# A change to a kernel

A Trainium2 kernel in raw Bass. Each change is traced through the code before it is run; then its result is given, and at the end why.

## The inputs

From the reference program:

~~~python
kernel_name = 'mk_decoder_postln_d1_seqx_r8_ad8b84'
~~~

The reference program's inputs, by name, type and shape:

~~~text
x: float32 [4, 256, 256]
itok_BxS_13_99985: int32 [4, 256]
ctx_2048: float32 [4, 256, 256]
L0_attn_q_a_w: float32 [192, 256]
L0_attn_q_a_ln_w: float32 [192]
L0_attn_q_b_w: float32 [3072, 192]
L0_attn_kv_a_w: float32 [128, 256]
L0_attn_kv_a_ln_w: float32 [64]
L0_attn_kv_b_w: float32 [4096, 64]
L0_attn_o_w: float32 [256, 2048]
L0_ffn_w_gate: float32 [16, 256]
L0_ffn_wg: float32 [16, 256, 176]
L0_ffn_wu: float32 [16, 256, 176]
L0_ffn_wd: float32 [16, 176, 256]
L0_ffn_sg: float32 [256, 352]
L0_ffn_su: float32 [256, 352]
L0_ffn_sd: float32 [352, 256]
~~~

## The kernel

This version passes the check below. Parts that the changes do not touch are left out, as marked.

~~~python
from contextlib import ExitStack
import concourse.bass as bass
from concourse import mybir
ALU = mybir.AluOpType
ACT = mybir.ActivationFunctionType
AX = mybir.AxisListType.X
F32 = mybir.dt.float32
F16 = mybir.dt.float16
BF16 = mybir.dt.bfloat16
I32 = mybir.dt.int32
U32 = mybir.dt.uint32
P = 128
BATCH, SEQ, D = 4, 256, 256
TOKENS = BATCH * SEQ
TILES = TOKENS // P
TPB = SEQ // P
DC = D // P
HEADS, NOPE, ROPE, VD = 16, 128, 64, 128
QHD = NOPE + ROPE
SCALE = float(QHD) ** -0.5
QR, KR = 192, 64
QC = QR // 2
HD = KR + ROPE
QG = 4
GROUPS = HEADS // QG
CTX = 4
CTX_STEP = 12500 // CTX
EXPERTS, TOPK, INNER = 16, 4, 176
HALF = INNER // 2
SHARED = 2
# ... lines 31 to 34 left out
SLOT_TILES = (TOKENS * TOPK + EXPERTS * (P - 1)) // P
BLOCKS = (EXPERTS - 1) * TILES + SLOT_TILES
def decoder_layer(nc, xT, x, ids, wqkvT, qlnw, kvlnw, qnope, qpeT, kvb, woT, cosT, sinT, ctxT,
                  wgateT, wgu, wd, out):
    x2_dram = nc.dram_tensor("x2_dram", (TOKENS, D), F32, kind="Internal").ap()
    table = nc.dram_tensor("table", (BLOCKS * P, 2), U32, kind="Internal").ap()
    y_dram = nc.dram_tensor("y_dram", (TOKENS * TOPK + BLOCKS * P, D), F32, kind="Internal").ap()
    with ExitStack() as ctx:
        def sb(name, shape, dt=F32):
            return ctx.enter_context(nc.sbuf_tensor(name, shape, dt))
        def sem(name):
            return ctx.enter_context(nc.semaphore(name))
        bank = [ctx.enter_context(nc.psum_tensor(f"bank{i}", [P, 512], F32)) for i in range(8)]
        ident = sb("ident", [P, P])
# ... lines 49 to 54 left out
        before = sb("before", [P, EXPERTS, EXPERTS])
# ... lines 56 to 60 left out
        w_qkv = sb("w_qkv", [P, DC, QR + KR + ROPE])
# ... lines 62 to 68 left out
        area = sb("area", [P, (EXPERTS + SHARED) * 2 * D])
        w_down = area[0:HALF, :].rearrange("p (e c d) -> p e c d", e=EXPERTS + SHARED, c=2)
        raw_q = area[:, 0:HEADS * QR].rearrange("p (h r) -> p h r", h=HEADS)
        raw_kv = area[:, HEADS * QR:HEADS * (QR + 2 * KR)].rearrange("p (h t r) -> p h t r", h=HEADS, t=2)
        raw_o = area[:, HEADS * (QR + 2 * KR):HEADS * (QR + 2 * KR + D)].rearrange("p (h d) -> p h d", h=HEADS)
        x_t = sb("x_t", [P, DC, SEQ])
        rows = sb("rows", [P, TILES, D])
# ... lines 76 to 79 left out
        qn = sb("qn", [P, TPB, QR])
        kv_row = sb("kv_row", [P, TPB, HD])
# ... lines 82 to 84 left out
        k_t = sb("k_t", [P, SEQ])
        q_row_mem = sb("q_row_mem", [P, TPB * HEADS * HD])
        q_t_mem = sb("q_t_mem", [P, HEADS * SEQ])
        o_row_mem = sb("o_row_mem", [P, TPB * HEADS * KR])
        probs_mem = sb("probs_mem", [P, 3 * 3 * P])
        def carve(mem, parts):
            at, views = 0, []
            for width, pattern, sizes in parts:
                views.append(mem[:, at:at + width].rearrange(pattern, **sizes))
                at += width
            return views
        q_row, = carve(q_row_mem, [(TPB * HEADS * HD, "p (j h d) -> p j h d", dict(j=TPB, h=HEADS))])
        act_junk, k_cos, k_sin = carve(q_row_mem, [
# ... lines 98 to 100 left out
        o_row, = carve(o_row_mem, [(TPB * HEADS * KR, "p (j o) -> p j o", dict(j=TPB))])
        probs, = carve(probs_mem, [(9 * P, "p (r k) -> p r k", dict(r=3))])
        o_t, = carve(probs_mem, [(HEADS // 2 * P, "p (c t) -> p c t", dict(c=HEADS // 2))])
        pair = "p (r d) -> p r d", dict(r=2)
# ... lines 105 to 116 stand in the diff
            (YR * D, "p (r d) -> p r d", dict(r=YR)), (DC * P, "p (c t) -> p c t", dict(c=DC))])
        e_act_t = e_act_t[0:HALF]
# ... lines 119 to 125 left out
        turned = sb("turned", [P, TPB, DC, P])
# ... lines 127 to 159 left out
        weight = sb("weight", [P, TILES, TOPK])
        table_init = q_t_mem[:, 0:4 * P].bitcast(U32).rearrange("p (a n o) -> p a n o", a=2, o=2)
        idx = sb("idx", [P, IR, 2], U32)
        in_xt = sem("in_xt")
        in_wqkv = sem("in_wqkv")
# ... lines 165 to 171 stand in the diff
        in_ids = sem("in_ids")
        in_wctx = sem("in_wctx")
# ... lines 174 to 188 left out
        krope_done = sem("krope_done")
# ... lines 190 to 192 left out
        fturn_done = sem("fturn_done")
        fevac_done = sem("fevac_done")
# ... lines 195 to 206 left out
        exp_done = sem("exp_done")
# ... lines 208 to 255 left out
        s_act_done = sem("s_act_done")
        s_turn_done = sem("s_turn_done")
        s_actt_done = sem("s_actt_done")
        s_down_done = sem("s_down_done")
        s_sum_done = sem("s_sum_done")
# ... lines 261 to 268 left out
        e_xt_done = sem("e_xt_done")
        e_gu_done = sem("e_gu_done")
        e_silu_done = sem("e_silu_done")
        e_act_done = sem("e_act_done")
        e_aturn_done = sem("e_aturn_done")
        e_actt_done = sem("e_actt_done")
        e_down_done = sem("e_down_done")
        e_y_done = sem("e_y_done")
        mix_weight_made = sem("mix_weight_made")
        mix_done = sem("mix_done")
        mix_sum_done = sem("mix_sum_done")
        r3_stat = sem("r3_stat")
        r3_mom = sem("r3_mom")
# ... lines 282 to 293 stand in the diff
                    if step and 0 <= h - behind < HEADS:
                        yield step, b, h - behind
                yield from (step for at, step in tail if at == h)
# ... lines 297 to 304 stand in the diff
        def back_and_front(b):
            q, t = qproj_order(b + 1)
            yield from (("fturn", b + 1, 0), ("oturn", b, (0, 1)), ("oproj", b, 0),
                        ("oturn", b, (1, 0)), ("oturn", b, (1, 1)), ("fturn", b + 1, 1), q[0], ("oproj", b, 1),
# ... lines 309 to 313 left out
        def shared_order():
            for n in range(TILES + 1):
                if n == 0:
                    yield "s_turn", 0, 0
                if n < TILES:
                    yield "s_gate_up", 0, n
                    if n + 1 < TILES:
                        yield "s_turn", 0, n + 1
                if n >= 1:
                    yield "s_down", 0, n - 1
                if n < TILES:
                    yield "s_act_turn", 0, n
        def last_back(b):
            back = (("oturn", (0, 1)), 1, ("oproj", 0), ("oturn", (1, 0)), ("oturn", (1, 1)),
# ... lines 328 to 332 left out
            shared = list(shared_order())
            for step in back:
                if isinstance(step, int):
                    yield from shared[:step]
# ... lines 337 to 348 stand in the diff
                    yield from back_and_front(b)
                else:
                    yield from core_order(b, back_tail(b - 1) + [(HEADS + 3, ("oturn", b, (0, 0)))])
                    yield from last_back(b)
            for s in range(SLOT_TILES + 3):
# ... lines 354 to 359 stand in the diff
                if n >= 1:
                    yield "fin", 0, n - 1
        IDX_AHEAD, X_AHEAD = 7, 4
        ORDER = list(order())
        def run(steps):
            for name, b, i in ORDER:
                if name in steps:
                    steps[name](b, i)
        block = ctx.enter_context(nc.Block())
        @block.sync
        def _(sp):
            xt_v = xT.rearrange("(c p) t -> p c t", p=P)
            sp.dma_start(x_t[:, :, :], xt_v[:, :, 0:SEQ]).then_inc(in_xt, 16)
            sp.dma_start(w_qkv[:, :, :], wqkvT.rearrange("(c p) n -> p c n", p=P)).then_inc(in_wqkv, 16)
            sp.dma_start(w_qn[:, :], qlnw.partition_broadcast(P)).then_inc(in_norms, 16)
            sp.dma_start(w_kn[:, :], kvlnw.partition_broadcast(P)).then_inc(in_norms, 16)
# ... lines 376 to 385 stand in the diff
            sp.dma_start(w_ctx[:, :, :], ctxT.rearrange("(c p) n -> p c n", p=P)).then_inc(in_wctx, 16)
            sp.dma_start(w_gate[:, :, :], wgateT.rearrange("(c p) n -> p c n", p=P)).then_inc(in_wgate, 16)
            sp.wait_ge(const_made, 2)
# ... lines 389 to 391 left out
            sp.dma_start(w_gu[:, :, :, :], wgu.rearrange("(c p) e n -> p c e n", p=P)).then_inc(in_wgu, 16)
            sp.wait_ge(absorbed_o, 1)
            sp.dma_start(w_down, wd.rearrange("e (c p) d -> p e c d", p=HALF)).then_inc(in_wdown, 16)
            def next_x(b, h):
                if h == 0 and b + 1 < BATCH:
                    sp.wait_ge(qkv_done, TPB * (b + 1))
                    sp.dma_start(x_t[:, :, :], xt_v[:, :, (b + 1) * SEQ:(b + 2) * SEQ]).then_inc(in_xt, 16)
# ... lines 399 to 405 stand in the diff
                for s in range(IDX_AHEAD):
                    idx_load(s)
            def idx_load(s):
                if s >= SLOT_TILES:
                    return
                if s >= IR:
                    used = s - IR
                    sp.wait_ge(y_stored[used % YR], 16 * (used // YR + 1))
                block_no = sp.value_load(tile_block[0:1, s:s + 1], min_val=0, max_val=BLOCKS - 1)
# ... lines 415 to 440 stand in the diff
        def _(pool):
            def first_constants():
                pool.memset(minus_half[:, :], -0.5).then_inc(eye_made, 1)
                pool.memset(ident[:, :], 0.0).then_inc(eye_made, 1)
# ... lines 445 to 452 left out
            def constants(b, i):
                pool.wait_ge(eye_made, EYES)
                pool.tensor_copy(ident16[:, :], ident[:, :]).then_inc(masks_made, 1)
# ... lines 456 to 494 left out
            def q_rotary(b, jg):
# ... lines 496 to 498 left out
                if i + 1 - TPB * GROUPS > 0:
                    pool.wait_ge(qturn_done, i + 1 - TPB * GROUPS)
                pool.tensor_tensor(q_row[:, j, QG * g:QG * g + QG, KR:HD], q_cos[:, i % 2], q_sin[:, i % 2],
                                   ALU.add).then_inc(qrow_done, 1)
# ... lines 503 to 509 left out
            def route(b, j):
# ... lines 511 to 513 left out
                for k in range(TOPK):
                    pool.indirect_dma_start(out=table, out_offset=bass.IndirectOffsetOnAxis(ap=slot[:, n, k:k + 1], axis=0),
                                            in_=token_pair[:, n, k, :], in_offset=None).then_inc(scattered, 16)
            def gather_x(s):
# ... lines 518 to 525 stand in the diff
                pool.indirect_dma_start(out=xs[:, s % XR, :], out_offset=None, in_=x2_dram,
                                        in_offset=bass.IndirectOffsetOnAxis(ap=idx[:, s % IR, 0:1], axis=0))\
                    .then_inc(xs_in[s % XR], 16)
            def plan(b, i):
                for s in range(X_AHEAD):
                    gather_x(s)
            def e_turn(b, s):
                gather_x(s + X_AHEAD)
            def scatter_y(b, s):
                pool.wait_ge(e_y_done, s + 1)
                pool.indirect_dma_start(out=y_dram, out_offset=bass.IndirectOffsetOnAxis(ap=idx[:, s % IR, 1:2], axis=0),
                                        in_=ys[:, s % YR, :], in_offset=None).then_inc(y_stored[s % YR], 16)
# ... lines 538 to 544 left out
        def _(act):
            def mean_squares(b, j):
                n = TPB * b + j
                act.wait_ge(qkv_done, n + 1)
# ... lines 549 to 555 stand in the diff
                act.wait_ge(fturn_done, n + 1)
                if TPB * GROUPS * b > 0:
# ... lines 558 to 572 stand in the diff
            def q_absorbed(b, jg):
                j, g = jg
                i = GROUPS * (TPB * b + j) + g
                act.wait_ge(qrope_done, i + 1)
                if i + 1 - TPB * GROUPS > 0:
                    act.wait_ge(qturn_done, i + 1 - TPB * GROUPS)
                act.activation(q_row[:, j, QG * g:QG * g + QG, 0:KR], bank[g % 2][:, :].rearrange("p (h d) -> p h d", h=QG)[:, :, 0:KR], ACT.Copy).then_inc(abs_done, 1)
            def q_turned(b, jg):
# ... lines 581 to 587 left out
                act.activation(q_t[:, QG * g:QG * g + QG, j * P:(j + 1) * P], bank[2 + g % 2][:, :].rearrange("p (h t) -> p h t", h=QG), ACT.Copy).then_inc(qt_done, 1)
# ... lines 589 to 637 left out
            def s_gate_up(b, n):
                for s in range(SHARED):
# ... lines 640 to 642 left out
                    act.activation(s_gate[:, s, :], bank[s][:, 0:INNER], ACT.Silu).then_inc(s_silu_done, 1)
            def s_act_turn(b, n):
# ... lines 645 to 647 left out
                act.activation(s_act_t, bank[3][0:HALF, :].rearrange("p (s c t) -> p s c t", s=2, c=2), ACT.Copy).then_inc(s_actt_done, 1)
# ... lines 649 to 653 left out
            def e_turn(b, s):
# ... lines 655 to 657 left out
                act.activation(e_xt[:, s % 2], bank[s % 2][:, 0:D].rearrange("p (c t) -> p c t", c=DC), ACT.Copy).then_inc(e_xt_done, 1)
            def e_gate_up(b, s):
                act.wait_ge(e_gu_done, s + 1)
                if s - 1 > 0:
                    act.wait_ge(e_act_done, s - 1)
                act.activation(e_gate[:, s % 2, :], bank[2 + s % 2][:, 0:INNER], ACT.Silu).then_inc(e_silu_done, 1)
            def e_down(b, s):
                act.wait_ge(e_down_done, s + 1)
# ... lines 666 to 685 stand in the diff
                n = TPB * b + j
# ... lines 687 to 696 stand in the diff
                n = TPB * b + j
                if n == 0:
# ... lines 699 to 701 left out
                if HEADS * b > 0:
                    pe.wait_ge(phi_done, HEADS * b)
# ... lines 704 to 714 stand in the diff
                            mm = pe.matmul(bank[4 + 2 * c + half][0:QC, h * KR:(h + 1) * KR],
                                           raw_q[:, 8 * half + h, c * QC:(c + 1) * QC], raw_kv[:, 8 * half + h, 0, :],
                                           start=True, stop=True)
# ... lines 718 to 723 stand in the diff
                    mm = pe.matmul(bank[4 + h // 4][at:at + KR, (h // 2 % 2) * D:(h // 2 % 2 + 1) * D],
                                   raw_kv[:, h, 1, :], raw_o[:, h, :], start=True, stop=True)
                mm.then_inc(absorbed_o, 1)
            def qproj(b, jg):
                j, g = jg
                n = TPB * b + j
                i = GROUPS * n + g
                pe.wait_ge(fevac_done, 2 * n + 2)
# ... lines 732 to 739 stand in the diff
                    mm = pe.matmul(bank[g % 2][:, :], qn_t[:, c, j * P:(j + 1) * P],
                                   w_q[:, c, QG * g:QG * g + QG, :], start=(c == 0), stop=(c == 1))
                mm.then_inc(qproj_done, 1)
            def qturn(b, jg):
                j, g = jg
                n = TPB * b + j
                i = GROUPS * n + g
# ... lines 747 to 753 stand in the diff
                    mm = pe.transpose(bank[2 + g % 2][:, k * P:(k + 1) * P], q_row[:, j, QG * g + k, :], ident[:, :])
                mm.then_inc(qturn_done, 1)
            def scores(b, h):
                n = HEADS * b + h
                s = bank[h % 3]
                if h == 0:
                    pe.wait_ge(masks_made, MASKS)
                    pe.wait_ge(qt_done, TPB * GROUPS * (b + 1))
                    pe.wait_ge(fevac_done, 2 * TPB * (b + 1))
                else:
                    if 2 * (n - 2) > 0:
                        pe.wait_ge(exp_done, 2 * (n - 2))
# ... lines 766 to 770 left out
            def turn(b, h):
                n = HEADS * b + h
                pe.wait_ge(exp_done, 2 * n + 2)
# ... lines 774 to 782 left out
            def values(b, h):
# ... lines 784 to 791 left out
                for q, blocks in enumerate(((0,), (1, 2))):
                    at = (2 * (h % 2) + q) * (KR + 1)
# ... lines 794 to 798 left out
            def oturn(b, jh):
# ... lines 800 to 806 left out
                for k in range(4):
                    at = (4 * half + k) * P
# ... lines 809 to 870 left out
            def rank(b, j):
# ... lines 872 to 875 left out
                at = D + EXPERTS
# ... lines 877 to 879 left out
            def s_turn(b, n):
                if n == 0:
                    pe.wait_ge(exp_done, 2 * HEADS * BATCH)
                    pe.wait_ge(plo_done, HEADS * BATCH)
                if n > 1:
                    pe.wait_ge(s_actt_done, n - 1)
# ... lines 886 to 888 left out
            def s_gate_up(b, n):
                if n == 0:
                    pe.wait_ge(in_wgu, 16)
# ... lines 892 to 897 stand in the diff
                                       start=(c == 0), stop=(c == DC - 1))
                    mm.then_inc(s_gu_done, 1)
            def s_act_turn(b, n):
                pe.wait_ge(s_act_done, 2 * n + 2)
# ... lines 902 to 906 left out
            def s_down(b, n):
                if n == 0:
                    pe.wait_ge(in_wdown, 16)
# ... lines 910 to 915 stand in the diff
                mm.then_inc(s_down_done, 1)
# ... lines 917 to 920 left out
                    .then_inc(count_done, 1)
# ... lines 922 to 928 stand in the diff
                    mm = pe.transpose(bank[s % 2][:, c * P:(c + 1) * P], xs[:, s % XR, c * P:(c + 1) * P], ident[:, :])
                mm.then_inc(e_turn_done, 1)
            expert_of = {}
            def e_gate_up(b, s):
# ... lines 933 to 939 stand in the diff
                    pe.wait_ge(e_act_done, s - 1)
                for c in range(DC):
# ... lines 942 to 944 left out
            def e_act_turn(b, s):
                pe.wait_ge(e_act_done, s + 1)
                if s - 1 > 0:
                    pe.wait_ge(e_actt_done, s - 1)
# ... lines 949 to 952 left out
            def e_down(b, s):
                pe.wait_ge(e_actt_done, s + 1)
                if s - 1 > 0:
                    pe.wait_ge(e_y_done, s - 1)
                for c in range(2):
                    mm = pe.matmul(bank[6 + s % 2][:, 0:D], e_act_t[:, s % 2, c, :], w_down[:, bass.ds(expert_of[s], 1), c, :],
                                   start=(c == 0), stop=(c == 1))
# ... lines 960 to 972 stand in the diff
                 "turn": turn, "values": values, "oturn": oturn, "oproj": oproj, "x1turn": x1turn, "up": up,
                 "aturn": aturn, "down": down, "x2turn": x2turn, "gate": gate, "rank": rank,
                 "s_turn": s_turn, "s_gate_up": s_gate_up, "s_act_turn": s_act_turn, "s_down": s_down,
                 "count": count_all, "e_turn": e_turn, "e_gate_up": e_gate_up, "e_act_turn": e_act_turn,
# ... lines 977 to 983 stand in the diff
                for e in range(CTX):
                    if e == 0:
                        dve.tensor_scalar(picks[:, :, 0], ids_f[:, :], float(CTX_STEP), None, ALU.is_lt).then_inc(masks_step, 1)
                    elif e == CTX - 1:
                        dve.tensor_scalar(picks[:, :, e], ids_f[:, :], float(e * CTX_STEP), None, ALU.is_ge).then_inc(masks_step, 1)
                    else:
                        dve.wait_ge(masks_step, 2 * e)
                        dve.tensor_scalar(above[:, :], ids_f[:, :], float(e * CTX_STEP), None, ALU.is_ge).then_inc(masks_step, 1)
                        dve.wait_ge(masks_step, 2 * e + 1)
                        dve.scalar_tensor_tensor(out=picks[:, :, e], in0=ids_f[:, :], scalar=float((e + 1) * CTX_STEP),
                                                     in1=above[:, :], op0=ALU.is_lt, op1=ALU.mult).then_inc(masks_step, 1)
            def norm(b, j):
                n = TPB * b + j
                if n == 0:
                    dve.wait_ge(in_norms, 32)
# ... lines 999 to 1005 stand in the diff
                if n - 1 > 0:
                    dve.wait_ge(vlo_done, n - 1)
                dve.scalar_tensor_tensor(out=qn[:, j, :], in0=q[:, 0:QR], scalar=rms[:, 2 * j:2 * j + 1],
# ... lines 1009 to 1015 left out
                dve.tensor_tensor(k_cos[:, j, :], q[:, pe_at:pe_at + ROPE], cos[:, j, :], ALU.mult).then_inc(krope_done, 1)
                for a, c in ((0, half), (half, 0)):
                    dve.tensor_tensor(k_sin[:, j, a:a + half], q[:, pe_at + c:pe_at + c + half],
                                          sin[:, j, a:a + half], ALU.mult).then_inc(krope_done, 1)
                dve.wait_ge(krope_done, 3 * (n + 1))
                dve.tensor_tensor(kv_row[:, j, KR:HD], k_cos[:, j, :], k_sin[:, j, :], ALU.add).then_inc(kv_done, 1)
            def q_rope(b, jg):
# ... lines 1023 to 1035 left out
            def maxima(b, h):
# ... lines 1037 to 1043 left out
            def probs_lo(b, h):
# ... lines 1045 to 1050 left out
            def head_out(b, h):
# ... lines 1052 to 1054 left out
                pair = n // 2
# ... lines 1056 to 1124 left out
            def gate(b, j):
# ... lines 1126 to 1140 left out
                with nc.allow_low_precision(reason="sums of at most 8 ones are exact"):
                    dve.tensor_reduce(chosen[:, n, :], onehot[:, j].rearrange("p k e -> p e k"), AX, ALU.add).then_inc(chosen_done, 1)
                    dve.wait_ge(chosen_done, n + 1)
                    dve.tensor_tensor(seen[:, n + 1, :], seen[:, n, :], chosen[:, n, :], ALU.add).then_inc(seen_done, 1)
            def rank(b, j):
                n = TPB * b + j
                dve.wait_ge(rank_done, n + 1)
                at = D + EXPERTS
                dve.tensor_tensor(place[:, n, :], bank[4 + j][:, at:at + EXPERTS], region[:, :], ALU.add).then_inc(place_done, 1)
                dve.wait_ge(place_done, n + 1)
                dve.tensor_tensor(placed[:, j], onehot[:, j],
                                      place[:, n, :].unsqueeze(1).broadcast_to([P, TOPK, EXPERTS]), ALU.mult).then_inc(placed_done, 1)
                dve.wait_ge(placed_done, n + 1)
                dve.tensor_reduce(slot_f[:, n, :], placed[:, j], AX, ALU.add).then_inc(slotf_done, 1)
                dve.wait_ge(slotf_done, n + 1)
                dve.tensor_copy(slot[:, n, :], slot_f[:, n, :]).then_inc(slot_done, 1)
            def s_gate_up(b, n):
                for s in range(SHARED):
                    dve.wait_ge(s_silu_done, 2 * n + s + 1)
                    if n > 0:
                        dve.wait_ge(s_turn_done, n)
# ... lines 1162 to 1168 stand in the diff
                if part == 0:
                    dve.wait_ge(count_done, 1)
# ... lines 1171 to 1176 left out
                    dve.tensor_reduce(tiles_of[:, :], full[:, :, :], AX, ALU.add).then_inc(plan_step, 1)
# ... lines 1178 to 1181 left out
                    dve.tensor_scalar(step_up[:, 1:EXPERTS], tiles_of[:, 0:EXPERTS - 1], -1.0, float(TILES),
                                      ALU.mult, ALU.add).then_inc(plan_step, 1)
                    dve.wait_ge(plan_step, 5)
                    dve.tensor_reduce(base[:, :], prior[:, :, :], AX, ALU.add).then_inc(plan_step, 1)
# ... lines 1186 to 1200 left out
            def weights(b, i):
# ... lines 1202 to 1207 left out
                dve.tensor_reduce(soft_sum[:, :], shifted[:, :, :], AX, ALU.add).then_inc(soft_step, 1)
# ... lines 1209 to 1211 left out
                dve.tensor_tensor(weight[:, :, :], soft_top[:, :, :],
                                      soft_inv[:, :].unsqueeze(2).broadcast_to([P, TILES, TOPK]), ALU.mult).then_inc(weight_done, 1)
            def e_gate_up(b, s):
# ... lines 1215 to 1217 left out
                dve.tensor_tensor(e_act[:, s % 2, :], bank[2 + s % 2][:, INNER:GU], e_gate[:, s % 2, :], ALU.mult).then_inc(e_act_done, 1)
            def e_act_turn(b, s):
                dve.wait_ge(e_aturn_done, s + 1)
                if s - 1 > 0:
                    dve.wait_ge(e_down_done, s - 1)
                dve.tensor_copy(e_act_t[:, s % 2],
# ... lines 1224 to 1238 stand in the diff
                 "e_act_turn": e_act_turn, "mix": mix, "fin": last_norm})
def kernel(**inputs):
# ... lines 1241 to 1281 left out
~~~

## The check

Each version is built for the chip and then run in the instruction-level simulator with its race detector on. The run must end, and the outputs must be finite and agree with the reference within bounds. A version can fail by a data race, a semaphore race, a deadlock, NaN or inf, wrong values, a read of memory that it has not written, or a refusal by the build. The simulator fills memory that was never written with NaN and refuses most reads of bytes that still belong to an earlier tile.

## Change 1, to the kernel above

~~~diff
--- before.py
+++ after.py
@@ -105,12 +105,13 @@
         picked, gated, a_row, s_act_t = carve(o_row_mem, [(2 * D, *pair)] * 3 + [
             (4 * P, "p (s c t) -> p s c t", dict(s=2, c=2))])
         s_act_t = s_act_t[0:HALF]
-        XR, YR, IR, BR = 5, 3, 12, 3
-        s_gate, s_act, begun = carve(q_row_mem, [
-            (2 * INNER, *pair), (2 * INNER, *pair),
-            (SLOT_TILES * EXPERTS, "p (s e) -> p s e", dict(s=SLOT_TILES))])
-        back, fin = carve(q_row_mem, [(BR * TOPK * D, "p (r k d) -> p r k d", dict(r=BR, k=TOPK)), (2 * D, *pair)])
-        mix_weight, = carve(o_row_mem, [(2 * TOPK * P, "p (r k t) -> p r k t", dict(r=2, k=TOPK))])
+        XR, YR, IR = 5, 3, 12
+        s_gate, = carve(x_t[:, :, :].rearrange("p c t -> p (c t)"), [(2 * INNER, *pair)])
+        s_act, = carve(w_qkv[:, :, :].rearrange("p c n -> p (c n)"), [(2 * INNER, *pair)])
+        begun, = carve(q_row_mem, [(SLOT_TILES * EXPERTS, "p (s e) -> p s e", dict(s=SLOT_TILES))])
+        back, = carve(area, [(TILES * TOPK * D, "p (n k d) -> p n k d", dict(n=TILES, k=TOPK))])
+        fin, = carve(o_row_mem, [(2 * D, *pair)])
+        mix_weight, = carve(q_row_mem, [(TILES * TOPK * P, "p (n k t) -> p n k t", dict(n=TILES, k=TOPK))])
         xs, e_xt, e_gate, e_act, e_act_t, ys, s_xt = carve(q_t_mem, [
             (XR * D, "p (r d) -> p r d", dict(r=XR)), (4 * P, "p (r c t) -> p r c t", dict(r=2, c=2)),
             (2 * INNER, *pair), (2 * INNER, *pair), (4 * P, "p (r c t) -> p r c t", dict(r=2, c=2)),
@@ -165,7 +166,8 @@
         in_norms = sem("in_norms")
         in_rope = sem("in_rope")
         in_rawq = sem("in_rawq")
-        in_rawkv = sem("in_rawkv")
+        in_rawk = sem("in_rawk")
+        in_rawv = sem("in_rawv")
         in_wpe = sem("in_wpe")
         in_rawo = sem("in_rawo")
         in_x = sem("in_x")
@@ -282,12 +284,13 @@
         r3_eps = sem("r3_eps")
         r3_rstd = sem("r3_rstd")
         fin_done = sem("fin_done")
-        x2_stored = [sem(f"x2_stored{n}") for n in range(TILES)]
+        x2_stored = [sem(f"x2_stored{r}") for r in range(2)]
         idx_in = [sem(f"idx_in{r}") for r in range(IR)]
         xs_in = [sem(f"xs_in{r}") for r in range(XR)]
         y_stored = [sem(f"y_stored{r}") for r in range(YR)]
-        back_in = [sem(f"back_in{r}") for r in range(BR)]
+        back_in = [sem(f"back_in{r}") for r in range(TILES)]
         fin_stored = [sem(f"fin_stored{r}") for r in range(2)]
+        LATE = 4
         def core_order(b, tail=()):
             for h in range(HEADS + 6):
                 for behind, step in enumerate(("scores", "exp", None, "turn", "low", "values", "out")):
@@ -297,8 +300,8 @@
         def back_tail(b):
             return [(0, ("rank", b, 0)), (1, ("rank", b, 1))] if b >= 0 else []
         def front_tail(b):
-            return [(HEADS + 1, ("qkv", b, 0)), (HEADS + 1, ("qkv", b, 1)), (HEADS + 3, ("oturn", b - 1, (0, 0))),
-                    (HEADS + 4, ("norm", b, 0)), (HEADS + 4, ("norm", b, 1))]
+            return [(HEADS, ("qkv", b, 0)), (HEADS, ("qkv", b, 1)), (HEADS + 2, ("norm", b, 0)),
+                    (HEADS + 3, ("oturn", b - 1, (0, 0))), (HEADS + 5, ("norm", b, 1))]
         def qproj_order(b):
             groups = [(j, g) for j in range(TPB) for g in range(GROUPS)]
             return [("qproj", b, jg) for jg in groups], [("qturn", b, jg) for jg in groups]
@@ -337,12 +340,18 @@
                     del shared[:step]
                 else:
                     yield step[0], b, step[1]
-            yield from shared
+            yield from shared[:-LATE]
         def order():
             yield from (("qkv", 0, 0), ("qkv", 0, 1), ("norm", 0, 0), ("norm", 0, 1), ("absorb_q", 0, 0),
-                        ("fturn", 0, 0), ("fturn", 0, 1), ("absorb_o", 0, 0))
+                        ("fturn", 0, 0), ("fturn", 0, 1))
             q, t = qproj_order(0)
-            yield from (step for i in range(len(q) + 2) for step in q[i:i + 1] + t[i - 2:i - 1] if i >= 2 or step in q)
+            for i in range(len(q) + 2):
+                yield from q[i:i + 1]
+                if i == len(q):
+                    yield "absorb_o", 0, 0
+                if i >= 2:
+                    yield t[i - 2]
+            yield "keep_o", 0, 0
             for b in range(BATCH):
                 if b + 1 < BATCH:
                     yield from core_order(b, back_tail(b - 1) + front_tail(b + 1))
@@ -354,6 +363,10 @@
                 for behind, stage in enumerate(("e_turn", "e_gate_up", "e_act_turn", "e_down")):
                     if 0 <= s - behind < SLOT_TILES:
                         yield stage, 0, s - behind
+                if s % 5 == 4 and s // 5 < TILES:
+                    yield "diagonals", 0, s // 5
+            yield "back", 0, 0
+            yield from list(shared_order())[-LATE:]
             for n in range(TILES + 1):
                 if n < TILES:
                     yield "mix", 0, n
@@ -376,10 +389,12 @@
             sp.dma_start(cos[:, :, :], cosT.rearrange("(j p) r -> p j r", p=P)).then_inc(in_rope, 16)
             sp.dma_start(sin[:, :, :], sinT.rearrange("(j p) r -> p j r", p=P)).then_inc(in_rope, 16)
             sp.dma_start(raw_q, qnope.rearrange("h p r -> p h r")).then_inc(in_rawq, 16)
-            sp.dma_start(raw_kv, kvb.rearrange("(h t p) r -> p h t r", h=HEADS, t=2)).then_inc(in_rawkv, 16)
+            kvb_v = kvb.rearrange("(h t p) r -> p h t r", h=HEADS, t=2)
+            sp.dma_start(raw_kv[:, :, 0], kvb_v[:, :, 0]).then_inc(in_rawk, 16)
             qpe_v = qpeT.rearrange("(c p) h r -> p c h r", p=QC)
             for c in range(2):
                 sp.dma_start(w_q[:, c, :, KR:HD], qpe_v[:, c]).then_inc(in_wpe, 16)
+            sp.dma_start(raw_kv[:, :, 1], kvb_v[:, :, 1]).then_inc(in_rawv, 16)
             sp.dma_start(raw_o, woT.rearrange("(h p) d -> p h d", p=P)).then_inc(in_rawo, 16)
             sp.dma_start(rows[:, :, :], x.rearrange("(n p) d -> p n d", p=P)).then_inc(in_x, 16)
             sp.dma_start(ids_i[:, :], ids).then_inc(in_ids, 16)
@@ -399,7 +414,9 @@
             def x2_store(b, j):
                 n = TPB * b + j
                 sp.wait_ge(x2_done, n + 1)
-                sp.dma_start(x2_dram[n * P:(n + 1) * P, :], rows[:, n, :]).then_inc(x2_stored[n], 16)
+                if n >= 2:
+                    sp.wait_ge(x2_stored[n % 2], 16 * (n // 2))
+                sp.dma_start(x2_dram[n * P:(n + 1) * P, :], rows[:, n, :]).then_inc(x2_stored[n % 2], 16)
             def plan(b, i):
                 sp.wait_ge(plan_done, 2)
                 sp.wait_ge(scattered, 16 * TILES * TOPK)
@@ -415,26 +432,16 @@
                 sp.dma_start(idx[:, s % IR, :], table[bass.ds(block_no * P, P), :]).then_inc(idx_in[s % IR], 16)
             def e_turn(b, s):
                 idx_load(s + IDX_AHEAD)
-            def back_load(n):
-                if n >= TILES:
-                    return
-                if n == 0:
-                    for r in range(YR):
-                        sp.wait_ge(y_stored[r], 16 * len(range(r, SLOT_TILES, YR)))
-                if n >= BR:
-                    sp.wait_ge(mix_done, n - BR + 1)
-                sp.dma_start(back[:, n % BR], y_dram[n * P * TOPK:(n + 1) * P * TOPK, :]
-                             .rearrange("(p k) d -> p k d", k=TOPK)).then_inc(back_in[n % BR], 16)
-            def mix(b, n):
-                if n == 0:
-                    for ahead in range(BR):
-                        back_load(ahead)
-                if n >= 1:
-                    back_load(n + BR - 1)
+            def results_back(b, i):
+                for r in range(YR):
+                    sp.wait_ge(y_stored[r], 16 * len(range(r, SLOT_TILES, YR)))
+                for n in range(TILES):
+                    sp.dma_start(back[:, n], y_dram[n * P * TOPK:(n + 1) * P * TOPK, :]
+                                 .rearrange("(p k) d -> p k d", k=TOPK)).then_inc(back_in[n], 16)
             def store(b, n):
                 sp.wait_ge(fin_done, n + 1)
                 sp.dma_start(out[n * P:(n + 1) * P, :], fin[:, n % 2, :]).then_inc(fin_stored[n % 2], 16)
-            run({"scores": next_x, "x2": x2_store, "prepare": plan, "e_turn": e_turn, "mix": mix, "fin": store})
+            run({"scores": next_x, "x2": x2_store, "prepare": plan, "e_turn": e_turn, "back": results_back, "fin": store})
             for r in range(2):
                 sp.wait_ge(fin_stored[r], 16 * TILES // 2)
         @block.gpsimd
@@ -518,8 +525,8 @@
                 if s >= SLOT_TILES:
                     return
                 if s == 0:
-                    for n in range(TILES):
-                        pool.wait_ge(x2_stored[n], 16)
+                    for r in range(2):
+                        pool.wait_ge(x2_stored[r], 16 * TILES // 2)
                 pool.wait_ge(idx_in[s % IR], 16 * (s // IR + 1))
                 if s >= XR:
                     pool.wait_ge(e_turn_done, s - XR + 1)
@@ -549,7 +556,7 @@
                 if b > 0:
                     act.wait_ge(rms_eps_done, b)
                 for k, (at, w) in enumerate(((0, QR), (QR, KR))):
-                    act.activation(act_junk[:, j, at:at + w], bank[j][:, at:at + w], ACT.Square, scale=float(w) ** -0.5,
+                    act.activation(act_junk[:, j, at:at + w], bank[1 + j][:, at:at + w], ACT.Square, scale=float(w) ** -0.5,
                                    accum_out=ssq[:, 2 * j + k:2 * j + k + 1]).then_inc(ssq_done, 1)
             def latents_t(b, j):
                 n = TPB * b + j
@@ -558,15 +565,15 @@
                     act.wait_ge(qproj_done, TPB * GROUPS * b)
                 if HEADS * b > 0:
                     act.wait_ge(scores_done, HEADS * b)
-                turned = bank[2 + j][0:QC, 0:2 * P].rearrange("p (c t) -> p c t", c=2)
+                turned = bank[3 - j][0:QC, 0:2 * P].rearrange("p (c t) -> p c t", c=2)
                 act.activation(qn_t[:, :, j * P:(j + 1) * P], turned, ACT.Copy).then_inc(fevac_done, 1)
-                act.activation(k_t[:, j * P:(j + 1) * P], bank[2 + j][:, 2 * P:3 * P], ACT.Copy).then_inc(fevac_done, 1)
+                act.activation(k_t[:, j * P:(j + 1) * P], bank[3 - j][:, 2 * P:3 * P], ACT.Copy).then_inc(fevac_done, 1)
             def absorb_q(b, i):
                 for c in range(2):
                     for half in range(2):
                         act.wait_ge(absorbed_q, 2 * c + half + 1)
                         act.activation(w_q[:, c, 8 * half:8 * half + 8, 0:KR], bank[4 + 2 * c + half][0:QC, :].rearrange("p (h r) -> p h r", h=8), ACT.Copy).then_inc(absorbed_q_kept, 1)
-            def absorb_o(b, i):
+            def keep_o(b, i):
                 act.wait_ge(absorbed_o, 1)
                 for k in range(4):
                     act.activation(w_out[:, 2 * k:2 * k + 2, :], bank[4 + k][:, :].rearrange("p (h d) -> p h d", h=2), ACT.Copy).then_inc(absorbed_o_kept, 1)
@@ -666,20 +673,17 @@
                 if s >= YR:
                     act.wait_ge(y_stored[s % YR], 16 * (s // YR))
                 act.activation(ys[:, s % YR, :], bank[6 + s % 2][:, 0:D], ACT.Copy).then_inc(e_y_done, 1)
-            def mix(b, n):
+            def diagonals(b, n):
                 if n == 0:
                     act.wait_ge(weight_done, 1)
-                    act.wait_ge(e_y_done, SLOT_TILES)
-                if n >= 2:
-                    act.wait_ge(mix_done, n - 1)
                 for k in range(TOPK):
-                    act.activation(mix_weight[:, n % 2, k, :], ident[:, :], ACT.Copy, scale=weight[:, n, k:k + 1])\
+                    act.activation(mix_weight[:, n, k, :], ident[:, :], ACT.Copy, scale=weight[:, n, k:k + 1])\
                         .then_inc(mix_weight_made, 1)
-            run({"qkv": mean_squares, "fturn": latents_t, "absorb_q": absorb_q, "absorb_o": absorb_o, "qproj": q_absorbed, "qturn": q_turned,
+            run({"qkv": mean_squares, "fturn": latents_t, "absorb_q": absorb_q, "keep_o": keep_o, "qproj": q_absorbed, "qturn": q_turned,
                  "exp": exps, "turn": probs_hi, "oturn": o_turned, "x1turn": x1_turned, "act": gate_act,
                  "aturn": a_turned, "x2turn": x2_turned, "s_turn": s_turn, "s_gate_up": s_gate_up,
                  "s_act_turn": s_act_turn, "weights": weights, "e_turn": e_turn, "e_gate_up": e_gate_up,
-                 "e_down": e_down, "mix": mix})
+                 "e_down": e_down, "diagonals": diagonals})
         @block.tensor
         def _(pe):
             def qkv(b, j):
@@ -687,10 +691,10 @@
                 pe.wait_ge(in_xt, 16 * (b + 1))
                 if b == 0:
                     pe.wait_ge(in_wqkv, 16)
-                if 2 * HEADS * b > 0:
-                    pe.wait_ge(exp_done, 2 * HEADS * b)
+                if b > 0:
+                    pe.wait_ge(exp_done, 2 * (HEADS * b - 2 + j))
                 for c in range(DC):
-                    mm = pe.matmul(bank[j][:, 0:QR + HD], x_t[:, c, j * P:(j + 1) * P], w_qkv[:, c, :],
+                    mm = pe.matmul(bank[1 + j][:, 0:QR + HD], x_t[:, c, j * P:(j + 1) * P], w_qkv[:, c, :],
                                    start=(c == 0), stop=(c == DC - 1))
                 mm.then_inc(qkv_done, 1)
             def latents_turn(b, j):
@@ -704,11 +708,11 @@
                 if HEADS * b > 0:
                     pe.wait_ge(plo_done, HEADS * b)
                 for c in range(2):
-                    pe.transpose(bank[2 + j][0:QC, c * P:(c + 1) * P], qn[:, j, c * QC:(c + 1) * QC], ident[:, :])
-                pe.transpose(bank[2 + j][:, 2 * P:3 * P], kv_row[:, j, :], ident[:, :]).then_inc(fturn_done, 1)
+                    pe.transpose(bank[3 - j][0:QC, c * P:(c + 1) * P], qn[:, j, c * QC:(c + 1) * QC], ident[:, :])
+                pe.transpose(bank[3 - j][:, 2 * P:3 * P], kv_row[:, j, :], ident[:, :]).then_inc(fturn_done, 1)
             def absorb_q(b, i):
                 pe.wait_ge(in_rawq, 16)
-                pe.wait_ge(in_rawkv, 16)
+                pe.wait_ge(in_rawk, 16)
                 for c in range(2):
                     for half in range(2):
                         for h in range(8):
@@ -718,6 +722,7 @@
                         mm.then_inc(absorbed_q, 1)
             def absorb_o(b, i):
                 pe.wait_ge(in_rawo, 16)
+                pe.wait_ge(in_rawv, 16)
                 pe.wait_ge(absorbed_q_kept, 4)
                 for h in range(HEADS):
                     at = KR * (h % 2)
@@ -732,8 +737,10 @@
                 if i == 0:
                     pe.wait_ge(absorbed_q_kept, 4)
                     pe.wait_ge(in_wpe, 32)
+                if i % (TPB * GROUPS) == 0 and b > 0:
+                    pe.wait_ge(exp_done, 2 * HEADS * b)
                 if i % (TPB * GROUPS) < 2:
-                    pe.wait_ge(krope_done, 3 * (TPB * b + g + 1))
+                    pe.wait_ge(krope_done, 3 * TPB * b + 3)
                 if i - 1 > 0:
                     pe.wait_ge(abs_done, i - 1)
                 for c in range(2):
@@ -747,7 +754,7 @@
                 pe.wait_ge(abs_done, i + 1)
                 pe.wait_ge(qrow_done, i + 1)
                 if i % (TPB * GROUPS) < 2:
-                    pe.wait_ge(fevac_done, 2 * (TPB * b + g + 1))
+                    pe.wait_ge(fevac_done, 2 * TPB * (b + 1))
                 if i - 1 > 0:
                     pe.wait_ge(qt_done, i - 1)
                 for k in range(QG):
@@ -892,6 +899,8 @@
                 pe.wait_ge(s_xt_done, n + 1)
                 if n > 0:
                     pe.wait_ge(s_act_done, 2 * n)
+                if n == TILES - 1:
+                    pe.wait_ge(e_xt_done, SLOT_TILES)
                 for s in range(SHARED):
                     for c in range(DC):
                         mm = pe.matmul(bank[s][:, 0:GU], s_xt[:, c, :], w_gu[:, c, EXPERTS + s, :],
@@ -910,6 +919,8 @@
                 pe.wait_ge(s_actt_done, n + 1)
                 if n > 0:
                     pe.wait_ge(s_sum_done, n)
+                if n == TILES - 2:
+                    pe.wait_ge(e_act_done, SLOT_TILES)
                 for k in range(2 * SHARED):
                     mm = pe.matmul(bank[2][:, 0:D], s_act_t[:, k // 2, k % 2, :], w_down[:, EXPERTS + k // 2, k % 2, :],
                                    start=(k == 0), stop=(k == 2 * SHARED - 1))
@@ -922,7 +933,7 @@
             def e_turn(b, s):
                 pe.wait_ge(xs_in[s % XR], 16 * (s // XR + 1))
                 if s < 2:
-                    pe.wait_ge(s_act_done, 2 * TILES)
+                    pe.wait_ge(s_act_done, SHARED * (TILES - 1))
                 if s - 1 > 0:
                     pe.wait_ge(e_xt_done, s - 1)
                 for c in range(DC):
@@ -933,7 +944,8 @@
                 if s == 0:
                     pe.wait_ge(plan_done, 2)
                 if s < 2:
-                    pe.wait_ge(s_sum_done, TILES)
+                    pe.wait_ge(s_sum_done, TILES - 2)
+                    pe.wait_ge(s_actt_done, TILES - 1)
                 expert_of[s] = pe.value_load(tile_expert[0:1, s:s + 1], min_val=0, max_val=EXPERTS - 1)
                 pe.wait_ge(e_xt_done, s + 1)
                 if s - 1 > 0:
@@ -960,13 +972,13 @@
                 mm.then_inc(e_down_done, 1)
             def mix(b, n):
                 pe.wait_ge(mix_weight_made, TOPK * (n + 1))
-                pe.wait_ge(back_in[n % BR], 16 * (n // BR + 1))
+                pe.wait_ge(back_in[n], 16)
                 if n < 2:
-                    pe.wait_ge(e_xt_done, SLOT_TILES)
+                    pe.wait_ge(e_actt_done, SLOT_TILES)
                 else:
                     pe.wait_ge(mix_sum_done, n - 1)
                 for k in range(TOPK):
-                    mm = pe.matmul(bank[n % 2][:, 0:D], mix_weight[:, n % 2, k, :], back[:, n % BR, k, :],
+                    mm = pe.matmul(bank[4 + n % 2][:, 0:D], mix_weight[:, n, k, :], back[:, n, k, :],
                                    start=(k == 0), stop=(k == TOPK - 1))
                 mm.then_inc(mix_done, 1)
             run({"qkv": qkv, "fturn": latents_turn, "absorb_q": absorb_q, "absorb_o": absorb_o, "qproj": qproj, "qturn": qturn, "scores": scores,
@@ -977,7 +989,7 @@
                  "e_down": e_down, "mix": mix})
         @block.vector
         def _(dve):
-            def masks():
+            def masks(b, i):
                 dve.wait_ge(in_ids, 16)
                 dve.tensor_copy(ids_f[:, :], ids_i[:, :]).then_inc(masks_step, 1)
                 dve.wait_ge(masks_step, 1)
@@ -999,7 +1011,7 @@
                     dve.tensor_scalar(w_qn[:, :], w_qn[:, :], SCALE, None, ALU.mult).then_inc(norms_scaled, 1)
                     dve.wait_ge(norms_scaled, 1)
                     dve.wait_ge(in_rope, 32)
-                q = bank[j]
+                q = bank[1 + j]
                 dve.wait_ge(rms_done, b + 1)
                 if n - 1 > 0:
                     dve.wait_ge(fturn_done, n - 1)
@@ -1162,7 +1174,7 @@
                     dve.tensor_tensor(s_act[:, s, :], bank[s][:, INNER:GU], s_gate[:, s, :], ALU.mult).then_inc(s_act_done, 1)
             def s_down(b, n):
                 dve.wait_ge(s_down_done, n + 1)
-                dve.wait_ge(x2_stored[n], 16)
+                dve.wait_ge(x2_stored[n % 2], 16 * (n // 2 + 1))
                 dve.tensor_tensor(rows[:, n, :], bank[2][:, 0:D], rows[:, n, :], ALU.add).then_inc(s_sum_done, 1)
             def plan(b, part):
                 wide = [P, SLOT_TILES, EXPERTS]
@@ -1224,15 +1236,15 @@
                                     bank[4 + s % 2][0:HALF, 0:2 * P].rearrange("p (c t) -> p c t", c=2)).then_inc(e_actt_done, 1)
             def mix(b, n):
                 dve.wait_ge(mix_done, n + 1)
-                dve.tensor_tensor(rows[:, n, :], bank[n % 2][:, 0:D], rows[:, n, :], ALU.add).then_inc(mix_sum_done, 1)
+                dve.wait_ge(s_sum_done, n + 1)
+                dve.tensor_tensor(rows[:, n, :], bank[4 + n % 2][:, 0:D], rows[:, n, :], ALU.add).then_inc(mix_sum_done, 1)
                 dve.wait_ge(mix_sum_done, n + 1)
                 stats_of(r3_stat, r3_mom, n % 2, n, rows[:, n, :])
             def last_norm(b, n):
                 if n >= 2:
                     dve.wait_ge(fin_stored[n % 2], 16 * (n // 2))
                 normed(r3_rstd, n % 2, n, fin[:, n % 2, :], rows[:, n, :], fin_done)
-            masks()
-            run({"norm": norm, "qproj": q_rope, "scores": maxima, "low": probs_lo, "out": head_out,
+            run({"absorb_q": masks, "norm": norm, "qproj": q_rope, "scores": maxima, "low": probs_lo, "out": head_out,
                  "oproj": oproj, "x1": x1_norm, "up": up, "act": act_product, "down": down, "x2": x2_norm,
                  "gate": gate, "rank": rank,
                  "s_gate_up": s_gate_up, "s_down": s_down, "plan": plan, "weights": weights, "e_gate_up": e_gate_up,
~~~

### Trace

1. The diff, in order.
 - Carves: `s_gate` goes to `x_t`, `s_act` to `w_qkv`, `begun` to the start of `q_row_mem`; `back` becomes 8 tiles in `area`, `fin` goes to `o_row_mem`, `mix_weight` becomes 8 tiles in `q_row_mem`.
 - Semaphores: `in_rawkv` splits in two, `x2_stored` shrinks from 8 to 2, `back_in` grows from 3 to 8.
 - ORDER: the qkv/norm tail moves earlier, `absorb_o` later; `keep_o`, `diagonals` and `back` are new; the last 4 shared steps follow the expert loop.
 - SP: raw_kv is loaded in halves, x2 stores are chained, all results load at `back`.
 - Pool: waits 64 on each of two semaphores.
 - ACT: qkv reads `bank[1+j]`, fturn reads `bank[3-j]`, diagonals added.
 - PE: the same banks, new waits, mix in banks 4/5.
 - DVE: `masks` at absorb_q, q from `bank[1+j]`, mix waits s_sum_done.

2. Sizes. `x_t` has 2*256=512 floats per partition and s_gate needs 352. `w_qkv` has 2*320=640 and s_act needs 352. `q_row_mem` has 2*16*128=4096; mix_weight needs 8*4*128=4096, exact. `o_row_mem` has 2048, fin takes 0:512. `area` has 18*512=9216, back takes 8*4*256=8192. Semaphores: +1-6+5=0. Everything fits.

3. Does back overwrite live weights? w_down expert e occupies columns 512e to 512e+511, so shared experts 16 and 17 sit at 8192:9216. Back ends at 8192, so late `s_down` weights survive. Routed weights: SLOT_TILES=6128//128=47. `results_back` waits 16*16, 16*16 and 16*15 on y_stored; each scatter waited `e_y_done, s + 1`, which follows each e_down matmul. The same waits order y_dram writes before its reads. Closed.

4. mix_weight against begun (0:752). Diagonals(0) follows e_gate_up(3) on ACT, whose `e_gu_done` wait lies behind PE's `plan_done, 2`. The lines in plan that read begun are left out, but plan_done marks the finished tables made from it. Diagonals run at s=4,9,...,39, n=0..7, inside range(50). ACT waits weight_done once; no printed line of order() yields "weights" after the loop head, so it belongs to the left-out list of last_back, ahead of the loop. No cycle shows.

5. LATE=4. shared_order ends n=6: gate_up6, s_turn7, s_down5, act_turn6; n=7: gate_up7, s_down6, act_turn7; n=8: s_down7. The last four are gate_up7, s_down6, act_turn7, s_down7. `shared[:-LATE]` and `list(shared_order())[-LATE:]` partition them while at least four remain after the back list.
 Banks into the expert loop: e_turn (0/1) waits s_act_done 14, gate_up6's readers. e_gate_up (2/3) waits s_sum_done 6 (s_down5) and s_actt_done 7 (act_turn6). 
 Banks out: gate_up7 waits e_xt_done 47 for 0/1; s_down6 waits e_act_done 47 for bank 2, and PE passes that wait before act_turn7 writes bank 3. Closed in both directions.

6. Buffers of the late steps. s_act_t is at 1536:2048 of o_row_mem, fin at 0:512 over `picked`, whose use ended with the last act step. s_gate over x_t: the first Silu follows PE's shared matmuls, which follow qkv(3,1). s_act over w_qkv has the same chain. The s_xt slice stands apart in q_t_mem, so s_turn7's result survives 47 expert tiles.

7. mix. PE waits back_in[n] 16, mix_weight_made 4(n+1), and for n<2 e_actt_done 47, which frees banks 4/5; for n=2 mix_sum_done 1, for n=7 mix_sum_done 6. DVE adds after s_sum_done n+1; s_down6 and s_down7 precede mix in its queue. Fin reuse waits fin_stored 16*(n//2).

8. qkv under the attention core. Heads 13, 14, 15 sit in banks 1, 2, 0. qkv(b,0) waits exp_done 2(16b-2), through head 13: bank 1 free. qkv(b,1) waits 2(16b-1), through head 14: bank 2 free. Maxima reads come before exp. For b=1 the values are 28 and 30. Exp(14) is issued at h=15 and exp(15) at h=16 before the tail, so PE cannot wait on something behind ACT's mean_squares.

9. Next writers of those banks. qproj g=0 writes bank 0: the new wait exp_done 32b covers head 15. qproj g=1 writes bank 1: krope_done 6b+3 marks norm(b,0)'s last read of it. Bank 2 goes to latents_turn j=1, which transposes kv_row[:,1], whose last part carries kv_done after `krope_done, 3*(n+1)`; the wait on it is in left-out lines. Bank 3 goes to j=0 behind phi_done and plo_done 16b. qturn writes banks 2/3 after fevac_done 4(b+1), both evacuations. ACT's `bank[3 - j]` matches PE's.

10. Does the dropped per-g krope wait expose k_cos[1] and k_sin[1] in q_row_mem (576:640, 704:768)? Pool's q_rotary writes there for g=1. It follows qproj, and fturn(b,1), which consumes kv_row[:,1], precedes q[0] on PE. Ordered by data.

11. Does norm at HEADS+2 block DVE on itself? It needs rms_done b+1, from both qkv steps at HEADS, whose exps need maxima already issued. fturn_done 2b-1 is from the previous batch. The vlo_done producer is left out; values 2b-1 and 2b ask only for earlier batches. norm(b,1) at h=21 is inside range(22). No cycle.

12. Front. absorb_q reads t=0, waits in_rawk; absorb_o reads t=1, waits in_rawv and in_rawo. absorb_o appears once, at i=8, before t[6]; banks 4-7 wait absorbed_q_kept 4, and qproj/qturn use 0-3. keep_o follows on ACT. SP's w_down load still waits absorbed_o. DVE masks wait for in_ids, which SP issues before any wait on const_made. t[i-2] yields qturn 0 to 7, each once.

13. x2_stored shared by four DMAs each: could a later DMA fill an earlier wait? The Trainium skill's DMA page warns of two DMAs in flight on one semaphore. Store n waits 16*(n//2) on its own parity first: n=2 waits 16, n=7 waits 48. One is in flight at a time; DVE's 16*(n//2+1) and Pool's 64 are exact.

14. Weighing: no fault found. The riskiest new access is the bulk write of back over w_down while late s_down still reads it, closed by the column split at 8192 and the y_stored waits. Remaining risk is in left-out lines: plan, Pool's step table, and other banks of the core. The forecast is a pass.

Verdict before the run: it passes the check (chance of passing: 82 in 100).

### Result

The version passed the check.

## Why change 1 passed

A near version failed with a semaphore race:

~~~text
SemaphoreRace: PE (I-3170) waits for semaphore $105 in_rawkv >= 16, which can be met by SP (I-59) (incremented it to 16) and also by SP (I-62) (incremented it to 32): on hardware the wait may pass after either.
~~~

From that version to this one (the hunks that bear on the fault; 14 others are left out):

~~~diff
--- before.py
+++ after.py
@@ -167,5 +167,6 @@
         in_rope = sem("in_rope")
         in_rawq = sem("in_rawq")
-        in_rawkv = sem("in_rawkv")
+        in_rawk = sem("in_rawk")
+        in_rawv = sem("in_rawv")
         in_wpe = sem("in_wpe")
         in_rawo = sem("in_rawo")
@@ -387,9 +391,9 @@
             sp.dma_start(raw_q, qnope.rearrange("h p r -> p h r")).then_inc(in_rawq, 16)
             kvb_v = kvb.rearrange("(h t p) r -> p h t r", h=HEADS, t=2)
-            sp.dma_start(raw_kv[:, :, 0], kvb_v[:, :, 0]).then_inc(in_rawkv, 16)
+            sp.dma_start(raw_kv[:, :, 0], kvb_v[:, :, 0]).then_inc(in_rawk, 16)
             qpe_v = qpeT.rearrange("(c p) h r -> p c h r", p=QC)
             for c in range(2):
                 sp.dma_start(w_q[:, c, :, KR:HD], qpe_v[:, c]).then_inc(in_wpe, 16)
-            sp.dma_start(raw_kv[:, :, 1], kvb_v[:, :, 1]).then_inc(in_rawkv, 16)
+            sp.dma_start(raw_kv[:, :, 1], kvb_v[:, :, 1]).then_inc(in_rawv, 16)
             sp.dma_start(raw_o, woT.rearrange("(h p) d -> p h d", p=P)).then_inc(in_rawo, 16)
             sp.dma_start(rows[:, :, :], x.rearrange("(n p) d -> p n d", p=P)).then_inc(in_x, 16)
@@ -709,5 +713,5 @@
             def absorb_q(b, i):
                 pe.wait_ge(in_rawq, 16)
-                pe.wait_ge(in_rawkv, 16)
+                pe.wait_ge(in_rawk, 16)
                 for c in range(2):
                     for half in range(2):
@@ -719,5 +723,5 @@
             def absorb_o(b, i):
                 pe.wait_ge(in_rawo, 16)
-                pe.wait_ge(in_rawkv, 32)
+                pe.wait_ge(in_rawv, 16)
                 pe.wait_ge(absorbed_q_kept, 4)
                 for h in range(HEADS):
~~~

The place where the near version broke is the front, where one load became two. `absorb_q` reads `raw_kv[:, 8 * half + h, 0, :]` and must run before the second half is awaited. Each half now has its own semaphore, `in_rawk` and `in_rawv`, with one DMA adding 16 to each, so each `>= 16` can be met only by its own load.

In the near version both DMAs incremented `in_rawkv`. The message names PE (I-3170) waiting for `>= 16`, which SP (I-59) or SP (I-62) could meet. Nothing ordered their completions, so `absorb_q` could start while the t=0 half was still landing. Its later wait for 32 in `absorb_o` covered both halves and is not the wait named.

The message states the rule. The Trainium skill's DMA page supplies the ground: completions are not FIFO per issuing engine, and two DMAs in flight on one semaphore can fill each other's count. In the kernel before the change a single DMA fed `in_rawkv`, which made 16 exact.

The changed `x2_stored` also shares semaphores, but `sp.wait_ge(x2_stored[n % 2], 16 * (n // 2))` leaves one store in flight on each. The simulator passed this version; a chip run is not run.

The trace in hindsight. The forecast was right. Step 12 matched `in_rawk` to the t=0 read and `in_rawv` to the t=1 read, which closes the place where the near version failed. It did not ask whether another increment could meet either wait; step 13 put that question only to `x2_stored`, and answered it correctly. Step 1 is false in one detail: it says the qkv/norm tail moves earlier, but `("norm", b, 1)` moves from `HEADS + 4` to `HEADS + 5`, which is later; step 11 places it correctly at h=21. Steps 4, 9, 10 and 11 rested partly on left-out lines: the reads of `begun`, the wait for `kv_done`, the offsets of `k_cos` and `k_sin`, and the producer of `vlo_done`. The pass settles for the simulator that none of these fails there. Step 14 ranked `back` over `w_down` as riskiest; the near run shows a fault at the split load.

To carry over. When one DMA is split so that a consumer can start on the first part, check that no other DMA in flight increments the semaphore of that part's wait. Where two do share one, look for an order that puts the second increment after the first or after the consumer's wait.
